# A change to a kernel

A Trainium2 kernel in raw Bass. Each change is traced through the code before it is run; then its result is given, and at the end why.

## The inputs

From the reference program:

~~~python
kernel_name = 'mk_gnn_preln_d4_gnn_r8_570dd1'
~~~

The reference program's inputs, by name, type and shape:

~~~text
x: float32 [6250, 64]
src: int32 [206250]
dst: int32 [206250]
edge_attr_32: float32 [206250, 32]
edge_attr_64: float32 [206250, 64]
L0_gnn_beta: float32 [1]
L1_gnn_eps: float32 [1]
L1_gnn_W1: float32 [64, 128]
L1_gnn_b1: float32 [128]
L1_gnn_gamma1: float32 [128]
L1_gnn_beta1: float32 [128]
L1_gnn_W2: float32 [128, 64]
L1_gnn_b2: float32 [64]
L1_gnn_gamma2: float32 [64]
L1_gnn_beta2: float32 [64]
L2_gnn_W_e: float32 [160, 64]
L2_gnn_b_e: float32 [64]
L2_gnn_W_v: float32 [128, 64]
L2_gnn_b_v: float32 [64]
~~~

## The kernel

This version passes the check below. Parts that the changes do not touch are left out, as marked.

~~~python
import numpy as np
import concourse.bass as bass
from concourse import mybir
from contextlib import ExitStack
F32 = mybir.dt.float32
I32 = mybir.dt.int32
I16 = mybir.dt.int16
ALU = mybir.AluOpType
ACT = mybir.ActivationFunctionType
AX = mybir.AxisListType
N, E, D = 6250, 206250, 64
D_EDGE = 32
P = 128
NT = -(-N // P)
NPAD = P * NT
# ... lines 16 to 21 stand in the diff
NO_NODE = 16384
MAX_PASSES = N // W + 1
BIG = 1.0e30
LN_EPS = BN_EPS = 1e-5
ROW0 = D + 2
# ... lines 27 to 33 stand in the diff
    with ctx:
        def sb(name, shape, dt=F32):
            return ctx.enter_context(nc.sbuf_tensor(name, shape, dt))
        def ps(name, shape):
            return ctx.enter_context(nc.psum_tensor(name, shape, F32))
        def sem(name):
            return ctx.enter_context(nc.semaphore(name))
        def dram(name, shape, dt=F32):
            return nc.dram_tensor(name, shape, dt, kind="Internal").ap()
        h0_rows = dram("h0_rows", (NPAD, ROW0))
        h_rows = [dram(f"h_rows{i}", (NPAD, D)) for i in range(3)]
        win_rows = [dram(f"win_rows{i}", (NROWS, D)) for i in range(2)]
# ... lines 46 to 52 stand in the diff
        arena = sb("arena", [P, NT * ST0])
        state = arena[:, :].rearrange("p (t f) -> p t f", f=ST0)
        cat = arena[:, 0:NT * 2 * D].rearrange("p (t f) -> p t f", f=2 * D)
        y1t = arena[:, 0:NPAD]
        hT = sb("hT", [P, NPAD])
        ident = sb("ident", [P, P])
        ones = sb("ones", [P, P])
        col = sb("col", [P, 8, NT])
        w1_sb = sb("w1_sb", [D, 2 * D])
        w2_sb = sb("w2_sb", [2 * D, D])
        wsd_sb = sb("wsd_sb", [D + 1, 2 * D])
        wv_sb = sb("wv_sb", [2 * D, D])
        bv_sb = sb("bv_sb", [P, D])
        par = sb("par", [P, 8])
# ... lines 67 to 73 stand in the diff
        base = sb("base", [1, C], I32)
# ... lines 75 to 82 stand in the diff
        lhs = sb("lhs", [W + D_EDGE, 2, EC])
        off_window = sb("off_window", [W, 2, EC])
# ... lines 85 to 94 stand in the diff
        ps_a = ps("ps_a", [P, 512])
        ps_b = ps("ps_b", [P, 512])
        banks = [ps_t[:, 4 * i:4 * i + 4, :].rearrange("p a b -> p (a b)") for i in range(4)]
        def iota_rows():
            return iota_row[:, 1, :].rearrange("p (o w) -> p o w", o=1).to_broadcast([P, G, W])
        def per_edge(a):
            return a.rearrange("p (g o) -> p g o", o=1).to_broadcast([P, G, W])
        def per_node(a):
            return a.rearrange("p (t o) -> p t o", o=1).to_broadcast([P, NT, D])
        def node_rows(table, width):
            return table[0:NPAD, 0:width].rearrange("(p t) f -> p t f", t=NT)
        s_load = sem("s_load")
        s_vec = sem("s_vec")
        s_act = sem("s_act")
        s_pool = sem("s_pool")
# ... lines 110 to 116 stand in the diff
            counts[which.name] = counts.get(which.name, 0) + by
            return counts.get(which.name, 0)
        def at(which):
            return counts.get(which.name, 0)
        def link(eng, ins):
            eng.wait_ge(s_vec, bump(s_vec, ins))
        with nc.Block() as block:
            @block.sync
            def _(sp):
                def load(dst, src):
                    bump(s_load, sp.dma_start(dst, src), 16)
                load(x[:, :, :], x_in.rearrange("(p t) f -> p t f", t=NT))
                load(src_sb[:, :], src_c)
                load(arena[:, 0:T].bitcast(I32), dst_c)
                load(hT[0:C, 0:EC].bitcast(I32), dst_r)
                with nc.allow_non_contiguous_dma("a value per partition"):
                    load(par[:, 0:1], b1.rearrange("(p o) -> p o", o=1))
                    load(par[:, 1:2], gamma1.rearrange("(p o) -> p o", o=1))
                    load(par[:, 2:3], beta1.rearrange("(p o) -> p o", o=1))
                    load(par[0:D, 3:4], b2.rearrange("(p o) -> p o", o=1))
                    load(par[0:D, 4:5], gamma2.rearrange("(p o) -> p o", o=1))
                    load(par[0:D, 5:6], beta2.rearrange("(p o) -> p o", o=1))
                    load(par[:, 6:7], beta.rearrange("(p o) -> p o", o=1).to_broadcast([P, 1]))
                    load(par[:, 7:8], eps.rearrange("(p o) -> p o", o=1).to_broadcast([P, 1]))
# ... lines 141 to 143 left out
                load(wsd_sb[0:D, D:2 * D], w_e[D + D_EDGE:2 * D + D_EDGE, :])
                load(wsd_sb[D:D + 1, D:2 * D], b_e.rearrange("(o f) -> o f", o=1))
                for j in range(2):
                    load(win[W:W + D_EDGE, j, :], w_e[D:D + D_EDGE, :])
                load(wv_sb[:, :], w_v)
                load(bv_sb[:, :], b_v.rearrange("(o f) -> o f", o=1).to_broadcast([P, D]))
            @block.gpsimd
            def _(pool):
                pool.memset(ident[:, :], 0.0).then_inc(s_pool, 1)
                pool.wait_ge(s_pool, 1)
                pool.affine_select(out=ident[:, :], in_=ident[:, :], compare_op=ALU.not_equal, fill=1.0,
                                   base=0, pattern=[[-1, P]], channel_multiplier=1).then_inc(s_pool, 1)
                pool.iota(iota_row[:, 0, :], pattern=[[1, W]], base=0, channel_multiplier=0,
                          allow_small_or_imprecise_dtypes=True).then_inc(s_pool, 1)
                pool.iota(iota_col[:, 0:1], pattern=[[0, 1]], base=0, channel_multiplier=1,
                          allow_small_or_imprecise_dtypes=True).then_inc(s_pool, 1)
                pool.wait_ge(s_pool, 4)
            @block.vector
# ... lines 162 to 168 stand in the diff
            @block.vector
            def _(dve):
                dst, dstf, real = hT[0:C, 0:EC].bitcast(I32), hT[0:C, 2048:2048 + EC], hT[0:C, 4096:4096 + EC]
                link(dve, dve.tensor_copy(dstf, dst))
                link(dve, dve.tensor_reduce(stat[0:C, 0:1], dstf, AX.X, ALU.min))
                link(dve, dve.tensor_scalar(real, dstf, float(N), None, ALU.is_lt))
                link(dve, dve.tensor_tensor(real, dstf, real, ALU.mult))
                link(dve, dve.tensor_reduce(stat[0:C, 2:3], real, AX.X, ALU.max))
                link(dve, dve.tensor_tensor(stat[0:C, 1:2], stat[0:C, 2:3], stat[0:C, 0:1], ALU.subtract))
                counts["spans known"] = at(s_vec)
                link(dve, dve.tensor_scalar(rel16[0:C, :], dstf, stat[0:C, 0:1], None, ALU.subtract))
                counts["rows relative"] = at(s_vec)
                dve.wait_ge(s_spans, 16)
                link(dve, dve.tensor_copy(base0[0:1, :], spans[0:1, :, 0]))
                link(dve, dve.tensor_reduce(stat[0:1, 4:5], spans[0:1, :, 1], AX.X, ALU.max))
# ... lines 184 to 186 left out
                link(dve, dve.tensor_scalar(passes[0:1, 1:2], passes[0:1, 0:1], 1.0, None, ALU.add))
                link(dve, dve.tensor_copy(dcol[:, 0:T], arena[:, 0:T].bitcast(I32)))
                link(dve, dve.tensor_tensor(
                    dcol[:, 0:T].rearrange("p (c g) -> p c g", g=G),
                    dcol[:, 0:T].rearrange("p (c g) -> p c g", g=G),
                    spans[:, :, 0:1].to_broadcast([P, C, G]), ALU.subtract))
            @block.sync
            def _(sp):
                sp.wait_ge(s_vec, counts["spans known"])
                sp.dma_start(span_d, stat[0:C, 0:2]).then_inc(s_store, 16)
                sp.wait_ge(s_store, 16)
                sp.dma_start(spans[:, :, :], span_d.rearrange("(o c) f -> o c f", o=1)
# ... lines 199 to 207 stand in the diff
                link(dve, dve.memset(arena[:, :], 0.0))
                link(dve, dve.memset(state[:, :, S_MAX:S_MAX + 1], -BIG))
                counts["zeroed"] = at(s_vec)
            @block.sync
            def _(sp):
                sp.wait_ge(s_vec, counts["zeroed"])
                bump(s_store, sp.dma_start(node_rows(state0, ST0), state), 16)
                bump(s_store, sp.dma_start(state0[NPAD:NROWS, :], state[:, 0, :]), 16)
                for table in sums + win_rows:
                    bump(s_store, sp.dma_start(node_rows(table, D), tmp[:, :, :]), 16)
                    bump(s_store, sp.dma_start(table[NPAD:NROWS, :], tmp[:, 0, :]), 16)
                sp.wait_ge(s_store, at(s_store))
        def layernorm_relu():
            mean, var = col[:, 0, :], col[:, 1, :]
            with nc.Block() as block:
                @block.vector
                def _(dve):
                    link(dve, dve.tensor_reduce(mean, x[:, :, :], AX.X, ALU.add))
                    link(dve, dve.tensor_scalar(mean, mean, 1.0 / D, None, ALU.mult))
                    link(dve, dve.tensor_tensor(h[:, :, :], x[:, :, :], per_node(mean), ALU.subtract))
                    link(dve, dve.tensor_tensor(tmp[:, :, :], h[:, :, :], h[:, :, :], ALU.mult))
                    link(dve, dve.tensor_reduce(var, tmp[:, :, :], AX.X, ALU.add))
                    link(dve, dve.tensor_scalar(var, var, 1.0 / D, LN_EPS, ALU.mult, ALU.add))
                    counts["variance"] = at(s_vec)
# ... lines 232 to 236 left out
                def _(act):
                    act.wait_ge(s_vec, counts["variance"])
                    bump(s_act, act.activation(var, var, ACT.Sqrt))
        def transpose_nodes(rows, width, to):
            first, done = at(s_pe), at(s_vec)
            by_node = to.rearrange("f (p t) -> f t p", t=NT)
            starts = list(range(0, NT, 4))
            with nc.Block() as block:
                @block.tensor
                def _(pe):
                    for n, t0 in enumerate(starts):
                        if n >= 2:
                            pe.wait_ge(s_vec, done + n - 1)
                        for t in range(t0, min(t0 + 4, NT)):
                            last = pe.transpose(banks[n % 2][0:width, (t - t0) * P:(t - t0 + 1) * P],
# ... lines 252 to 262 left out
        def project(weights, rows_in, to, bias, gamma, shift, width, stats):
            pe0, act0 = at(s_pe), at(s_act)
            mv, scale = bna[0:width, 0:2], bna[0:width, 2:3]
# ... lines 266 to 290 left out
            with nc.Block() as block:
                @block.vector
                def _(dve):
                    dve.wait_ge(s_act, at(s_act) + 1)
                    link(dve, dve.reciprocal(scale, scale))
                    link(dve, dve.tensor_tensor(scale, scale, gamma, ALU.mult))
                    link(dve, dve.tensor_tensor(bna[0:width, 3:4], mv[:, 0:1], scale, ALU.mult))
                    link(dve, dve.tensor_tensor(bna[0:width, 4:5], shift, bna[0:width, 3:4], ALU.subtract))
                    counts["affine"] = at(s_vec)
                @block.scalar
                def _(act):
                    bump(s_act, act.activation(scale, scale, ACT.Sqrt))
                    act.wait_ge(s_vec, counts["affine"])
                    bump(s_act, act.activation(to, to, ACT.Relu, scale=scale, bias=bna[0:width, 4:5]))
                    act.wait_ge(s_act, at(s_act))
        def store_rows(pairs):
            with nc.Block() as block:
                @block.sync
                def _(sp):
                    for table, rows in pairs:
                        bump(s_store, sp.dma_start(table, rows), 16)
                    sp.wait_ge(s_store, at(s_store))
        def load_rows(rows, table):
            with nc.Block() as block:
                @block.sync
                def _(sp):
# ... lines 317 to 326 stand in the diff
        def start_counts(eng, *names):
            for name in names:
                eng.sem_inc(e[name], START[name])
        def start_windows():
            with nc.Block() as block:
                @block.vector
                def _(dve):
                    bump(s_vec, dve.tensor_copy(base[:, :], base0[:, :]))
                    bump(s_vec, dve.tensor_copy(iota_row[:, 1, :], iota_row[:, 0, :]))
                    link(dve, dve.tensor_copy(iota_col[:, 1:2], iota_col[:, 0:1]))
        def next_windows():
            with nc.Block() as block:
                @block.vector
                def _(dve):
                    dve.tensor_scalar(base[:, :], base[:, :], float(W), float(N), ALU.add, ALU.min)
                    dve.tensor_scalar(iota_row[:, 1, :], iota_row[:, 1, :], float(W), None, ALU.add)
                    dve.tensor_scalar(iota_col[:, 1:2], iota_col[:, 1:2], float(W), None, ALU.add)
        def over_windows(one_pass):
            start_windows()
            n = nc.values_load(passes[0:1, 1:2], min_val=1, max_val=MAX_PASSES)
# ... lines 347 to 364 stand in the diff
                    for t in range(G):
                        pool.indirect_dma_start(
# ... lines 367 to 524 stand in the diff
        def sum_pass(table, total):
            with nc.Block() as block:
                @block.gpsimd
                def _(pool):
                    gather_chunks(pool, table, D)
# ... lines 530 to 553 stand in the diff
                            dve.tensor_tensor(st_out[:, 0:D], st_in[:, 0:D], ps_a[0:W, 0:D],
# ... lines 555 to 563 stand in the diff
            act.dma_start(st_in[:, 0:D], rows).then_inc(e["state"], 16)
            act.wait_ge(e["merged"], done("merged", k))
            act.dma_start(rows, st_out[:, 0:D]).then_inc(e["stored"], 16)
            act.wait_ge(e["stored"], k * 16 + 16)
        def message_pass():
            with nc.Block() as block:
                @block.gpsimd
                def _(pool):
# ... lines 572 to 622 stand in the diff
                            dve.tensor_tensor(weighted[:, :, :], g[:, j, :, 0:D], ps_x[:, 0:G, :],
                                              ALU.add).then_inc(e["score"], 1)
                            dve.wait_ge(e["state"], k * 16 + 16)
                            dve.wait_ge(e["summed"], done("summed", k))
                            dve.tensor_tensor(st_out[:, 0:D], st_in[:, 0:D], ps_a[0:W, 0:D],
# ... lines 628 to 636 stand in the diff
                            act.activation(weighted[:, :, :], weighted[:, :, :], ACT.Relu
                                           ).then_inc(e["p"], 1)
                            act.wait_ge(e["merged"], done("merged", k))
                            act.dma_start(rows, st_out[:, 0:D]).then_inc(e["stored"], 16)
                            act.wait_ge(e["stored"], k * 16 + 16)
        layernorm_relu()
        norm, inv = col[:, 0, :], col[:, 1, :]
        with nc.Block() as block:
            @block.vector
            def _(dve):
                link(dve, dve.tensor_tensor(tmp[:, :, :], h[:, :, :], h[:, :, :], ALU.mult))
                link(dve, dve.tensor_reduce(norm, tmp[:, :, :], AX.X, ALU.add))
                counts["squares"] = at(s_vec)
                link(dve, dve.tensor_copy(state[:, :, 0:D], h[:, :, :]))
                link(dve, dve.memset(state[:, :, D:D + 1], 1.0))
# ... lines 652 to 654 left out
                link(dve, dve.tensor_copy(state[:, :, D + 1:D + 2], col[:, 1, :].rearrange("p (t o) -> p t o", o=1)))
                link(dve, dve.tensor_tensor(tmp[:, :, :], h[:, :, :], per_node(inv), ALU.mult))
            @block.scalar
            def _(act):
                act.wait_ge(s_vec, counts["squares"])
                bump(s_act, act.activation(norm, norm, ACT.Sqrt))
        store_rows([(node_rows(h0_rows, ROW0), state[:, :, 0:ROW0]), (node_rows(win_rows[0], D), tmp[:, :, :])])
# ... lines 662 to 688 left out
        with nc.Block() as block:
# ... lines 690 to 693 left out
            def _(pe):
                for n, t0 in enumerate(starts):
                    if n >= 2:
                        pe.wait_ge(s_vec, vec0 + n - 1)
                    for t in range(t0, min(t0 + 8, NT)):
                        last = pe.transpose(banks[n % 2][:, (t - t0) * D:(t - t0 + 1) * D], by_node[:, t, :],
# ... lines 700 to 712 left out
        with nc.Block() as block:
# ... lines 714 to 718 left out
            def _(pe):
                pe.wait_ge(s_vec, vec0 + 1)
                for n, t0 in enumerate(starts):
                    if n >= 2:
                        pe.wait_ge(s_vec, vec0 + n)
                    for t in range(t0, min(t0 + 4, NT)):
                        last = pe.matmul(banks[n % 2][:, (t - t0) * P:(t - t0 + 1) * P], hT_nodes[:, t, :],
# ... lines 726 to 745 left out
        with nc.Block() as block:
# ... lines 747 to 750 left out
            def _(pe):
                for n, t0 in enumerate(starts):
                    if n >= 2:
                        pe.wait_ge(s_vec, vec0 + n - 1)
                    for t in range(t0, min(t0 + 8, NT)):
                        last = pe.matmul(banks[n % 2][:, (t - t0) * D:(t - t0 + 1) * D], cat_nodes[:, t, :],
# ... lines 757 to 772 left out
        with nc.Block() as block:
# ... lines 774 to 778 left out
            def _(sp):
                sp.wait_ge(s_vec, counts["x"])
                bump(s_store, sp.dma_start(out.rearrange("(p t) f -> p t f", t=NT), x[:, :, :]), 16)
                sp.wait_ge(s_store, at(s_store))
# ... lines 783 to 793 left out
def lay_out(inputs):
# ... lines 795 to 798 left out
    dst = edges(a["dst"].astype(np.int32), NO_NODE)
# ... lines 800 to 812 left out
~~~

## The check

Each version is built for the chip and then run in the instruction-level simulator with its race detector on. The run must end, and the outputs must be finite and agree with the reference within bounds. A version can fail by a data race, a semaphore race, a deadlock, NaN or inf, wrong values, a read of memory that it has not written, or a refusal by the build. The simulator fills memory that was never written with NaN and refuses most reads of bytes that still belong to an earlier tile.

## Change 1, to the kernel above

~~~diff
--- before.py
+++ after.py
@@ -16,6 +16,8 @@
 NROWS = NPAD + P
 G = 14
 C = -(-E // (P * G))
+NS = 4
+GROUPS = C // NS
 T = C * G
 EC = G * P
 W = 64
@@ -27,7 +29,7 @@
 ST0 = 2 * D + 3
 S_DEN, S_MAX, S_EA, S_DEG = D, D + 1, D + 2, 2 * D + 2
 NQ = -(-NPAD // 512)
-assert C % 2 == 0 and N + W <= NROWS
+assert C % NS == 0 and NS % 2 == 0 and N + W <= NROWS
 def gnn_layers(nc, x_in, src_c, dst_c, dst_r, ea32_t, ea64_c, beta, eps, w1, b1, gamma1, beta1,
                w2, b2, gamma2, beta2, w_e, b_e, w_v, b_v, out):
     ctx = ExitStack()
@@ -46,7 +48,7 @@
         state0 = dram("state0", (NROWS, ST0))
         sums = [dram(f"sums{i}", (NROWS, D)) for i in range(3)]
         span_d = dram("span_d", (C, 2))
-        rel_rows = dram("rel_rows", (C + 1, EC), I16)
+        rel_rows = dram("rel_rows", (C, EC), I16)
         x = sb("x", [P, NT, D])
         h = sb("h", [P, NT, D])
         tmp = sb("tmp", [P, NT, D])
@@ -67,7 +69,7 @@
         bn1 = sb("bn1", [P, NQ, 6])
         bna = sb("bna", [P, 8])
         src_sb = sb("src_sb", [P, T], I32)
-        dcol = sb("dcol", [P, T + G])
+        dcol = sb("dcol", [P, T])
         iota_row = sb("iota_row", [P, 2, W])
         iota_col = sb("iota_col", [P, 2])
         base0 = sb("base0", [1, C], I32)
@@ -75,8 +77,8 @@
         spans = sb("spans", [P, C, 2])
         stat = sb("stat", [P, 8])
         passes = sb("passes", [1, 2], I32)
-        idx = sb("idx", [P, 2, G], I32)
-        g = sb("g", [P, 2, G, ROW0])
+        idx = sb("idx", [P, NS, G], I32)
+        g = sb("g", [P, NS, G, ROW0])
         onehot = sb("onehot", [P, 2, G, W])
         weighted = sb("weighted", [P, G, W])
         product = sb("product", [P, G, W])
@@ -85,10 +87,10 @@
         drow = sb("drow", [W, 2, EC], I16)
         ea = sb("ea", [P, 2, G, D + 1])
         win = sb("win", [W + D_EDGE, 2, D])
-        sc = sb("sc", [P, 4, G])
+        sc = sb("sc", [P, 2, 4, G])
         st_in = sb("st_in", [W, ST0])
         st_out = sb("st_out", [W, ST0])
-        mrg = sb("mrg", [W, 8])
+        mrg = sb("mrg", [W, 2, 8])
         rel16 = weighted[:, :, :].rearrange("p g w -> p (g w)").bitcast(I16)[:, 0:EC]
         ps_x = ps("ps_x", [P, 16, W])
         ps_t = ps("ps_t", [P, 16, P])
@@ -110,7 +112,6 @@
         s_pe = sem("s_pe")
         s_store = sem("s_store")
         s_spans = sem("s_spans")
-        d_step = sem("d_step")
         counts = {}
         def bump(which, ins, by=1):
             ins.then_inc(which, by)
@@ -162,7 +163,6 @@
             def _(dve):
                 dve.memset(ea[:, :, :, D:D + 1], 1.0)
                 dve.memset(wsd_sb[D:D + 1, 0:D], 0.0)
-                dve.memset(dcol[:, T:T + G], float(NO_NODE))
                 link(dve, dve.memset(tmp[:, :, :], 0.0))
                 dve.wait_ge(s_load, at(s_load))
         with nc.Block() as block:
@@ -199,9 +199,8 @@
                              .to_broadcast([P, C, 2])).then_inc(s_spans, 16)
                 sp.wait_ge(s_vec, counts["rows relative"])
                 sp.dma_start(rel_rows[0:C, :], rel16[0:C, :]).then_inc(s_store, 16)
-                sp.dma_start(rel_rows[C:C + 1, :], rel16[0:1, :]).then_inc(s_store, 16)
-                sp.wait_ge(s_store, 48)
-                counts[s_store.name] = 48
+                sp.wait_ge(s_store, 32)
+                counts[s_store.name] = 32
         with nc.Block() as block:
             @block.vector
             def _(dve):
@@ -317,10 +316,10 @@
                     bump(s_load, sp.dma_start(rows, table), 16)
                     sp.wait_ge(s_load, at(s_load))
         e = {name: sem("e_" + name) for name in (
-            "idx", "gathering", "reducing", "loading", "product", "columns", "rows0", "rows1", "rel0", "rel1", "attr0", "attr1", "win0", "win1", "hot", "dst",
+            "idx", "gathering", "reducing", "loading", "product", "columns", "dot", "new_top", "scaled", "spreading", "rows0", "rows1", "rows2", "rows3", "rel0", "rel1", "attr0", "attr1", "win0", "win1", "hot", "dst",
             "score", "spread", "top", "topped", "lowered", "p", "weighted", "summed", "attr_summed",
             "state", "pair", "scales", "merged", "stored")}
-        START = {"hot": 2, "dst": 2, "summed": 2, "attr_summed": 2,
+        START = {"hot": 2, "dst": 2, "summed": 4, "attr_summed": 2, "topped": 2,
                  "lowered": 1, "merged": 1, "top": 1, "score": 1, "product": 1}
         def done(name, k):
             return k + 1 + START.get(name, 0)
@@ -347,18 +346,16 @@
             with nc.Fori(0, n):
                 nc.gpsimd.dma_reset()
                 nc.all_engine_barrier()
-                for s in [*e.values(), d_step]:
+                for s in e.values():
                     nc.sync.sem_clear(s)
                 nc.all_engine_barrier()
                 one_pass()
                 next_windows()
-        def chunks(eng):
-            return eng.Fori(0, C // 2)
         def gather_chunks(pool, table, width):
-            with pool.Fori(0, C // 2) as i:
-                for j in range(2):
-                    k = i * 2 + j
-                    pool.wait_ge(e["summed"], done("summed", k - 2))
+            with pool.Fori(0, GROUPS) as i:
+                for j in range(NS):
+                    k = i * NS + j
+                    pool.wait_ge(e["summed"], done("summed", k - NS))
                     pool.tensor_copy(idx[:, j, :], src_sb[:, bass.ds(k * G, G)]).then_inc(e["idx"], 1)
                     pool.wait_ge(e["idx"], k + 1)
                     pool.sem_inc(e["gathering"], 1)
@@ -367,158 +364,178 @@
                             g[:, j, t, 0:width], None, table,
                             bass.IndirectOffsetOnAxis(ap=idx[:, j, t:t + 1], axis=0)
                         ).then_inc(e[f"rows{j}"], 16)
-            for j in range(2):
-                pool.wait_ge(e[f"rows{j}"], C // 2 * G * 16)
+            for j in range(NS):
+                pool.wait_ge(e[f"rows{j}"], GROUPS * G * 16)
         def window_of(eng, k):
             return eng.value_load(base[0:1, bass.ds(k, 1)], min_val=0, max_val=N)
         def attention_pass():
+            def loads(i, j):
+                return i * (NS * 8) + j // 2 * 16 + 16
+            def over_chunks(eng, step):
+                with eng.Fori(0, GROUPS - 1) as i:
+                    for j in range(NS):
+                        step(i, j, True)
+                for j in range(NS):
+                    step(GROUPS - 1, j, j < NS - 1)
             with nc.Block() as block:
                 @block.gpsimd
                 def _(pool):
                     gather_chunks(pool, h0_rows, ROW0)
                 @block.sync
                 def _(sp):
-                    def load_rel(k, j):
-                        sp.dma_start(drow[:, j, :], rel_rows[bass.ds(k, 1), :]
-                                     .to_broadcast([W, EC])).then_inc(e[f"rel{j}"], 16)
-                    with sp.Fori(0, C // 2) as i:
-                        for j in range(2):
-                            k = i * 2 + j
+                    with sp.Fori(0, GROUPS) as i:
+                        for j in range(NS):
+                            k, s = i * NS + j, j % 2
                             window = window_of(sp, k)
                             sp.wait_ge(e["hot"], done("hot", k - 2))
                             sp.sem_inc(e["loading"], 1)
-                            load_rel(k, j)
+                            sp.dma_start(drow[:, s, :], rel_rows[bass.ds(k, 1), :]
+                                         .to_broadcast([W, EC])).then_inc(e[f"rel{s}"], 16)
                             sp.wait_ge(e["dst"], done("dst", k - 2))
                             sp.sem_inc(e["loading"], 1)
-                            sp.dma_start(win[0:W, j, :], win_rows[0][bass.ds(window, W), :]
-                                         ).then_inc(e[f"win{j}"], 16)
+                            sp.dma_start(win[0:W, s, :], win_rows[0][bass.ds(window, W), :]
+                                         ).then_inc(e[f"win{s}"], 16)
                             sp.wait_ge(e["attr_summed"], done("attr_summed", k - 2))
                             sp.sem_inc(e["loading"], 1)
-                            sp.dma_start(ea[:, j, :, 0:D], ea64_c[bass.ds(k, 1), :, :, :]
-                                         .rearrange("o p g f -> (o p) g f")).then_inc(e[f"attr{j}"], 16)
-                    sp.wait_ge(e["hot"], done("hot", C - 2))
-                    load_rel(C, 0)
+                            sp.dma_start(ea[:, s, :, 0:D], ea64_c[bass.ds(k, 1), :, :, :]
+                                         .rearrange("o p g f -> (o p) g f")).then_inc(e[f"attr{s}"], 16)
                 @block.tensor
                 def _(pe):
-                    start_counts(pe, "dst", "summed", "attr_summed")
-                    def spread_rows(k, j, loaded):
+                    start_counts(pe, "dst", "summed", "attr_summed", "topped")
+                    def spread_rows(i, j):
+                        k, s = i * NS + j, j % 2
                         pe.wait_ge(e["hot"], done("hot", k))
-                        pe.wait_ge(e[f"win{j}"], loaded)
+                        pe.wait_ge(e[f"win{s}"], loads(i, j))
                         pe.wait_ge(e["product"], done("product", k - 1))
                         for t in range(G):
-                            last = pe.matmul(ps_x[:, t, :], lhs[0:W, j, t * P:(t + 1) * P],
-                                             win[0:W, j, :], start=True, stop=True)
+                            last = pe.matmul(ps_x[:, t, :], lhs[0:W, s, t * P:(t + 1) * P],
+                                             win[0:W, s, :], start=True, stop=True)
                         last.then_inc(e["dst"], 1)
-                    def rest(k, j, attributes, ahead):
+                    def spread_scores(i, j):
+                        k, s = i * NS + j, j % 2
+                        pe.wait_ge(e["top"], done("top", k - 1))
                         pe.wait_ge(e["score"], done("score", k))
-                        pe.wait_ge(e["top"], done("top", k - 1))
+                        pe.sem_inc(e["spreading"], 1)
                         for t in range(G):
-                            last = pe.transpose(ps_t[0:W, t, :], sc[:, 0, t:t + 1].to_broadcast([P, W]),
+                            last = pe.transpose(ps_t[0:W, t, :], sc[:, s, 0, t:t + 1].to_broadcast([P, W]),
                                                 ident[:, :])
                         last.then_inc(e["spread"], 1)
-                        if ahead is not None:
-                            spread_rows(k + 1, 1 - j, ahead)
+                    def step(i, j, more):
+                        k, s = i * NS + j, j % 2
+                        if more:
+                            spread_rows(i + (j + 1) // NS, (j + 1) % NS)
+                        pe.wait_ge(e["merged"], done("merged", k - 1))
                         pe.wait_ge(e["top"], done("top", k))
                         for t in range(G):
-                            last = pe.matmul(ps_a[:, P + t:P + t + 1], lhs[0:W, j, t * P:(t + 1) * P],
-                                             mrg[:, 0:1], start=True, stop=True)
+                            last = pe.matmul(ps_a[:, P + t:P + t + 1], lhs[0:W, s, t * P:(t + 1) * P],
+                                             mrg[:, s, 0:1], start=True, stop=True)
                         last.then_inc(e["topped"], 1)
                         pe.wait_ge(e["columns"], k + 1)
-                        pe.wait_ge(e[f"attr{j}"], attributes)
-                        pe.wait_ge(e["merged"], done("merged", k - 1))
+                        pe.wait_ge(e[f"attr{s}"], loads(i, j))
                         for t in range(G):
-                            last = pe.matmul(ps_b[0:W, 0:D + 1], onehot[:, j, t, :], ea[:, j, t, :],
+                            last = pe.matmul(ps_b[0:W, 0:D + 1], onehot[:, s, t, :], ea[:, s, t, :],
                                              start=(t == 0), stop=(t == G - 1))
                         last.then_inc(e["attr_summed"], 1)
+                        if more:
+                            spread_scores(i + (j + 1) // NS, (j + 1) % NS)
                         pe.wait_ge(e["weighted"], k + 1)
                         for t in range(G):
                             last = pe.matmul(ps_a[0:W, 0:D + 1], weighted[:, t, :], g[:, j, t, 0:D + 1],
                                              start=(t == 0), stop=(t == G - 1))
                         last.then_inc(e["summed"], 1)
-                    spread_rows(0, 0, 16)
-                    with pe.Fori(0, C // 2 - 1) as i:
-                        rest(i * 2, 0, i * 16 + 16, i * 16 + 16)
-                        rest(i * 2 + 1, 1, i * 16 + 16, i * 16 + 32)
-                    rest(C - 2, 0, C // 2 * 16, C // 2 * 16)
-                    rest(C - 1, 1, C // 2 * 16, None)
+                    spread_rows(0, 0)
+                    spread_scores(0, 0)
+                    over_chunks(pe, step)
                 @block.vector
                 def _(dve):
                     start_counts(dve, "hot", "lowered", "merged", "top", "score", "product")
-                    def one_hots(k, j, loaded):
-                        dve.wait_ge(e["summed"], done("summed", k - 2))
+                    def one_hots(i, j):
+                        k, s = i * NS + j, j % 2
+                        dve.wait_ge(e["topped"], done("topped", k - 2))
+                        dve.wait_ge(e[f"rel{s}"], loads(i, j))
+                        dve.tensor_scalar(lhs[0:W, s, :], drow[:, s, :], iota_col[0:W, 1:2], None,
+                                          ALU.is_equal)
+                        dve.tensor_scalar(off_window[:, s, :], drow[:, s, :], iota_col[0:W, 1:2], -BIG,
+                                          ALU.not_equal, ALU.mult).then_inc(e["hot"], 1)
+                    def scores(i, j):
+                        k, s = i * NS + j, j % 2
+                        dve.wait_ge(e[f"rows{j}"], i * (16 * G) + 16 * G)
+                        dve.wait_ge(e["dst"], done("dst", k))
+                        dve.tensor_tensor(product[:, :, :], g[:, j, :, 0:D], ps_x[:, 0:G, :],
+                                          ALU.mult).then_inc(e["product"], 1)
+                        dve.wait_ge(e["product"], done("product", k))
+                        dve.tensor_reduce(sc[:, s, 1, :], product[:, :, :], AX.X, ALU.add
+                                          ).then_inc(e["dot"], 1)
+                        dve.wait_ge(e["dot"], k + 1)
+                        dve.scalar_tensor_tensor(sc[:, s, 0, :], sc[:, s, 1, :], par[:, 6:7],
+                                                 g[:, j, :, D + 1], ALU.mult, ALU.mult
+                                                 ).then_inc(e["score"], 1)
+                    def maxima(i, j):
+                        k, s = i * NS + j, j % 2
+                        dve.wait_ge(e["spread"], k + 1)
+                        dve.sem_inc(e["reducing"], 1)
+                        dve.tensor_tensor_reduce(
+                            out=off_window[:, s, :].rearrange("w (g p) -> w g p", p=P),
+                            in0=ps_t[0:W, 0:G, :],
+                            in1=off_window[:, s, :].rearrange("w (g p) -> w g p", p=P),
+                            scale=1.0, scalar=-BIG, op0=ALU.add, op1=ALU.max,
+                            accum_out=mrg[:, s, 0:1]).then_inc(e["top"], 1)
+                    def step(i, j, more):
+                        k, s = i * NS + j, j % 2
+                        i1, j1 = i + (j + 1) // NS, (j + 1) % NS
                         dve.wait_ge(e["attr_summed"], done("attr_summed", k - 2))
-                        dve.wait_ge(e[f"rel{j}"], loaded)
-                        dve.tensor_scalar(lhs[0:W, j, :], drow[:, j, :], iota_col[0:W, 1:2], None,
-                                          ALU.is_equal)
-                        dve.tensor_scalar(off_window[:, j, :], drow[:, j, :], iota_col[0:W, 1:2], -BIG,
-                                          ALU.not_equal, ALU.mult).then_inc(e["hot"], 1)
-                    def columns(k, j):
-                        dve.tensor_tensor(onehot[:, j, :, :], per_edge(dcol[:, bass.ds(k * G, G)]),
+                        dve.tensor_tensor(onehot[:, s, :, :], per_edge(dcol[:, bass.ds(k * G, G)]),
                                           iota_rows(), ALU.is_equal).then_inc(e["columns"], 1)
-                    one_hots(0, 0, 16)
-                    columns(0, 0)
-                    with dve.Fori(0, C // 2) as i:
-                        for j in range(2):
-                            k = i * 2 + j
-                            dve.wait_ge(e[f"rows{j}"], i * (16 * G) + 16 * G)
-                            dve.wait_ge(e["dst"], done("dst", k))
-                            dve.tensor_tensor(product[:, :, :], g[:, j, :, 0:D], ps_x[:, 0:G, :],
-                                              ALU.mult).then_inc(e["product"], 1)
-                            dve.wait_ge(e["product"], done("product", k))
-                            dve.tensor_reduce(sc[:, 1, :], product[:, :, :], AX.X, ALU.add
-                                              ).then_inc(d_step, 1)
-                            dve.wait_ge(d_step, k * 3 + 1)
-                            dve.scalar_tensor_tensor(sc[:, 0, :], sc[:, 1, :], par[:, 6:7], g[:, j, :, D + 1],
-                                                     ALU.mult, ALU.mult).then_inc(e["score"], 1)
-                            one_hots(k + 1, 1 - j, i * 16 + 16 * (1 + j))
-                            dve.wait_ge(e["spread"], k + 1)
-                            dve.sem_inc(e["reducing"], 1)
-                            dve.tensor_tensor_reduce(
-                                out=off_window[:, j, :].rearrange("w (g p) -> w g p", p=P),
-                                in0=ps_t[0:W, 0:G, :],
-                                in1=off_window[:, j, :].rearrange("w (g p) -> w g p", p=P),
-                                scale=1.0, scalar=-BIG, op0=ALU.add, op1=ALU.max,
-                                accum_out=mrg[:, 0:1]).then_inc(e["top"], 1)
-                            dve.wait_ge(e["state"], k * 16 + 16)
-                            dve.wait_ge(e["top"], done("top", k))
-                            dve.tensor_tensor(mrg[:, 1:2], mrg[:, 0:1], st_in[:, S_MAX:S_MAX + 1],
-                                              ALU.max).then_inc(d_step, 1)
-                            dve.wait_ge(d_step, k * 3 + 2)
-                            dve.tensor_tensor(mrg[:, 2:3], st_in[:, S_MAX:S_MAX + 1], mrg[:, 1:2],
-                                              ALU.subtract)
-                            dve.tensor_tensor(mrg[:, 3:4], mrg[:, 0:1], mrg[:, 1:2],
-                                              ALU.subtract).then_inc(e["pair"], 1)
-                            columns(k + 1, 1 - j)
-                            dve.wait_ge(e["topped"], k + 1)
-                            dve.tensor_tensor(sc[:, 2, :], sc[:, 0, :], ps_a[:, P:P + G],
-                                              ALU.subtract).then_inc(e["lowered"], 1)
-                            dve.wait_ge(e["p"], k + 1)
-                            dve.tensor_tensor(weighted[:, :, :], onehot[:, j, :, :], per_edge(sc[:, 3, :]),
-                                              ALU.mult).then_inc(e["weighted"], 1)
-                            dve.wait_ge(e["scales"], k + 1)
-                            dve.tensor_scalar(st_out[:, 0:D + 1], st_in[:, 0:D + 1], mrg[:, 4:5], None,
-                                              ALU.mult).then_inc(d_step, 1)
-                            dve.tensor_copy(st_out[:, S_MAX:S_MAX + 1], mrg[:, 1:2])
-                            dve.wait_ge(e["attr_summed"], done("attr_summed", k))
-                            dve.tensor_tensor(st_out[:, S_EA:ST0], st_in[:, S_EA:ST0],
-                                              ps_b[0:W, 0:D + 1], ALU.add)
-                            dve.wait_ge(e["summed"], done("summed", k))
-                            dve.wait_ge(d_step, k * 3 + 3)
-                            dve.scalar_tensor_tensor(st_out[:, 0:D + 1], ps_a[0:W, 0:D + 1], mrg[:, 5:6],
-                                                     st_out[:, 0:D + 1], ALU.mult, ALU.add
-                                                     ).then_inc(e["merged"], 1)
+                        dve.wait_ge(e["state"], k * 16 + 16)
+                        dve.wait_ge(e["top"], done("top", k))
+                        dve.tensor_tensor(mrg[:, s, 1:2], mrg[:, s, 0:1], st_in[:, S_MAX:S_MAX + 1],
+                                          ALU.max).then_inc(e["new_top"], 1)
+                        dve.wait_ge(e["new_top"], k + 1)
+                        dve.tensor_tensor(mrg[:, s, 2:3], st_in[:, S_MAX:S_MAX + 1], mrg[:, s, 1:2],
+                                          ALU.subtract)
+                        dve.tensor_tensor(mrg[:, s, 3:4], mrg[:, s, 0:1], mrg[:, s, 1:2],
+                                          ALU.subtract).then_inc(e["pair"], 1)
+                        dve.wait_ge(e["topped"], done("topped", k))
+                        dve.tensor_tensor(sc[:, s, 2, :], sc[:, s, 0, :], ps_a[:, P:P + G],
+                                          ALU.subtract).then_inc(e["lowered"], 1)
+                        if more:
+                            scores(i1, j1)
+                        dve.wait_ge(e["summed"], done("summed", k - 1))
+                        dve.wait_ge(e["p"], k + 1)
+                        dve.tensor_tensor(weighted[:, :, :], onehot[:, s, :, :], per_edge(sc[:, s, 3, :]),
+                                          ALU.mult).then_inc(e["weighted"], 1)
+                        if more:
+                            maxima(i1, j1)
+                        if more and not (type(i) is int and j == NS - 2):
+                            one_hots(i + (j + 2) // NS, (j + 2) % NS)
+                        dve.wait_ge(e["scales"], k + 1)
+                        dve.tensor_scalar(st_out[:, 0:D + 1], st_in[:, 0:D + 1], mrg[:, s, 4:5], None,
+                                          ALU.mult).then_inc(e["scaled"], 1)
+                        dve.tensor_copy(st_out[:, S_MAX:S_MAX + 1], mrg[:, s, 1:2])
+                        dve.wait_ge(e["attr_summed"], done("attr_summed", k))
+                        dve.tensor_tensor(st_out[:, S_EA:ST0], st_in[:, S_EA:ST0],
+                                          ps_b[0:W, 0:D + 1], ALU.add)
+                        dve.wait_ge(e["summed"], done("summed", k))
+                        dve.wait_ge(e["scaled"], k + 1)
+                        dve.scalar_tensor_tensor(st_out[:, 0:D + 1], ps_a[0:W, 0:D + 1], mrg[:, s, 5:6],
+                                                 st_out[:, 0:D + 1], ALU.mult, ALU.add
+                                                 ).then_inc(e["merged"], 1)
+                    one_hots(0, 0)
+                    one_hots(0, 1)
+                    scores(0, 0)
+                    maxima(0, 0)
+                    over_chunks(dve, step)
                 @block.scalar
                 def _(act):
-                    with act.Fori(0, C // 2) as i:
-                        for j in range(2):
-                            k = i * 2 + j
-                            window = window_of(act, k)
-                            rows = state0[bass.ds(window, W), :]
+                    with act.Fori(0, GROUPS) as i:
+                        for j in range(NS):
+                            k, s = i * NS + j, j % 2
+                            rows = state0[bass.ds(window_of(act, k), W), :]
                             act.dma_start(st_in[:, :], rows).then_inc(e["state"], 16)
                             act.wait_ge(e["pair"], k + 1)
-                            act.activation(mrg[:, 4:6], mrg[:, 2:4], ACT.Exp).then_inc(e["scales"], 1)
+                            act.activation(mrg[:, s, 4:6], mrg[:, s, 2:4], ACT.Exp).then_inc(e["scales"], 1)
                             act.wait_ge(e["lowered"], done("lowered", k))
-                            act.activation(sc[:, 3, :], sc[:, 2, :], ACT.Exp).then_inc(e["p"], 1)
+                            act.activation(sc[:, s, 3, :], sc[:, s, 2, :], ACT.Exp).then_inc(e["p"], 1)
                             act.wait_ge(e["merged"], done("merged", k))
                             act.dma_start(rows, st_out[:, :]).then_inc(e["stored"], 16)
                             act.wait_ge(e["stored"], k * 16 + 16)
@@ -530,24 +547,24 @@
                 @block.tensor
                 def _(pe):
                     start_counts(pe, "summed")
-                    with pe.Fori(0, C // 2) as i:
-                        for j in range(2):
-                            k = i * 2 + j
+                    with pe.Fori(0, GROUPS) as i:
+                        for j in range(NS):
+                            k = i * NS + j
                             pe.wait_ge(e["hot"], done("hot", k))
                             pe.wait_ge(e[f"rows{j}"], i * (16 * G) + 16 * G)
                             pe.wait_ge(e["merged"], done("merged", k - 1))
                             for t in range(G):
-                                last = pe.matmul(ps_a[0:W, 0:D], onehot[:, j, t, :], g[:, j, t, 0:D],
+                                last = pe.matmul(ps_a[0:W, 0:D], onehot[:, j % 2, t, :], g[:, j, t, 0:D],
                                                  start=(t == 0), stop=(t == G - 1))
                             last.then_inc(e["summed"], 1)
                 @block.vector
                 def _(dve):
                     start_counts(dve, "hot", "merged")
-                    with dve.Fori(0, C // 2) as i:
-                        for j in range(2):
-                            k = i * 2 + j
+                    with dve.Fori(0, GROUPS) as i:
+                        for j in range(NS):
+                            k = i * NS + j
                             dve.wait_ge(e["summed"], done("summed", k - 1))
-                            dve.tensor_tensor(onehot[:, j, :, :], per_edge(dcol[:, bass.ds(k * G, G)]),
+                            dve.tensor_tensor(onehot[:, j % 2, :, :], per_edge(dcol[:, bass.ds(k * G, G)]),
                                               iota_rows(), ALU.is_equal).then_inc(e["hot"], 1)
                             dve.wait_ge(e["state"], k * 16 + 16)
                             dve.wait_ge(e["summed"], done("summed", k))
@@ -555,9 +572,9 @@
                                               ALU.add).then_inc(e["merged"], 1)
                 @block.scalar
                 def _(act):
-                    with act.Fori(0, C // 2) as i:
-                        for j in range(2):
-                            k = i * 2 + j
+                    with act.Fori(0, GROUPS) as i:
+                        for j in range(NS):
+                            k = i * NS + j
                             add_window(act, total, k)
         def add_window(act, total, k):
             rows = total[bass.ds(window_of(act, k), W), :]
@@ -572,51 +589,51 @@
                     gather_chunks(pool, h_rows[1], D)
                 @block.sync
                 def _(sp):
-                    with sp.Fori(0, C // 2) as i:
-                        for j in range(2):
-                            k = i * 2 + j
+                    with sp.Fori(0, GROUPS) as i:
+                        for j in range(NS):
+                            k = i * NS + j
                             window = window_of(sp, k)
                             sp.wait_ge(e["hot"], done("hot", k - 2))
                             sp.sem_inc(e["loading"], 1)
-                            sp.dma_start(drow[:, j, :], rel_rows[bass.ds(k, 1), :]
-                                         .to_broadcast([W, EC])).then_inc(e[f"rel{j}"], 16)
+                            sp.dma_start(drow[:, j % 2, :], rel_rows[bass.ds(k, 1), :]
+                                         .to_broadcast([W, EC])).then_inc(e[f"rel{j % 2}"], 16)
                             sp.wait_ge(e["dst"], done("dst", k - 2))
                             sp.sem_inc(e["loading"], 1)
-                            sp.dma_start(lhs[W:W + D_EDGE, j, :], ea32_t[:, bass.ds(k * EC, EC)]
-                                         ).then_inc(e[f"attr{j}"], 16)
-                            sp.dma_start(win[0:W, j, :], win_rows[1][bass.ds(window, W), :]
-                                         ).then_inc(e[f"win{j}"], 16)
+                            sp.dma_start(lhs[W:W + D_EDGE, j % 2, :], ea32_t[:, bass.ds(k * EC, EC)]
+                                         ).then_inc(e[f"attr{j % 2}"], 16)
+                            sp.dma_start(win[0:W, j % 2, :], win_rows[1][bass.ds(window, W), :]
+                                         ).then_inc(e[f"win{j % 2}"], 16)
                 @block.tensor
                 def _(pe):
                     start_counts(pe, "dst", "summed")
-                    with pe.Fori(0, C // 2) as i:
-                        for j in range(2):
-                            k = i * 2 + j
+                    with pe.Fori(0, GROUPS) as i:
+                        for j in range(NS):
+                            k = i * NS + j
                             pe.wait_ge(e["hot"], done("hot", k))
-                            pe.wait_ge(e[f"attr{j}"], i * 16 + 16)
-                            pe.wait_ge(e[f"win{j}"], i * 16 + 16)
+                            pe.wait_ge(e[f"attr{j % 2}"], i * (NS * 8) + j // 2 * 16 + 16)
+                            pe.wait_ge(e[f"win{j % 2}"], i * (NS * 8) + j // 2 * 16 + 16)
                             pe.wait_ge(e["score"], done("score", k - 1))
                             for t in range(G):
-                                last = pe.matmul(ps_x[:, t, :], lhs[:, j, t * P:(t + 1) * P],
-                                                 win[:, j, :], start=True, stop=True)
+                                last = pe.matmul(ps_x[:, t, :], lhs[:, j % 2, t * P:(t + 1) * P],
+                                                 win[:, j % 2, :], start=True, stop=True)
                             last.then_inc(e["dst"], 1)
                             pe.wait_ge(e["p"], k + 1)
                             pe.wait_ge(e["merged"], done("merged", k - 1))
                             for t in range(G):
-                                last = pe.matmul(ps_a[0:W, 0:D], onehot[:, j, t, :], weighted[:, t, :],
+                                last = pe.matmul(ps_a[0:W, 0:D], onehot[:, j % 2, t, :], weighted[:, t, :],
                                                  start=(t == 0), stop=(t == G - 1))
                             last.then_inc(e["summed"], 1)
                 @block.vector
                 def _(dve):
                     start_counts(dve, "hot", "merged", "score")
-                    with dve.Fori(0, C // 2) as i:
-                        for j in range(2):
-                            k = i * 2 + j
+                    with dve.Fori(0, GROUPS) as i:
+                        for j in range(NS):
+                            k = i * NS + j
                             dve.wait_ge(e["summed"], done("summed", k - 1))
-                            dve.tensor_tensor(onehot[:, j, :, :], per_edge(dcol[:, bass.ds(k * G, G)]),
+                            dve.tensor_tensor(onehot[:, j % 2, :, :], per_edge(dcol[:, bass.ds(k * G, G)]),
                                               iota_rows(), ALU.is_equal)
-                            dve.wait_ge(e[f"rel{j}"], i * 16 + 16)
-                            dve.tensor_scalar(lhs[0:W, j, :], drow[:, j, :], iota_col[0:W, 1:2], None,
+                            dve.wait_ge(e[f"rel{j % 2}"], i * (NS * 8) + j // 2 * 16 + 16)
+                            dve.tensor_scalar(lhs[0:W, j % 2, :], drow[:, j % 2, :], iota_col[0:W, 1:2], None,
                                               ALU.is_equal).then_inc(e["hot"], 1)
                             dve.wait_ge(e[f"rows{j}"], i * (16 * G) + 16 * G)
                             dve.wait_ge(e["dst"], done("dst", k))
@@ -628,9 +645,9 @@
                                               ALU.add).then_inc(e["merged"], 1)
                 @block.scalar
                 def _(act):
-                    with act.Fori(0, C // 2) as i:
-                        for j in range(2):
-                            k = i * 2 + j
+                    with act.Fori(0, GROUPS) as i:
+                        for j in range(NS):
+                            k = i * NS + j
                             rows = sums[1][bass.ds(window_of(act, k), W), :]
                             act.dma_start(st_in[:, 0:D], rows).then_inc(e["state"], 16)
                             act.wait_ge(e["score"], done("score", k))
~~~

### Trace

**1. The hunks in order.**
- `NS = 4`, `GROUPS = C // NS`; the assert is widened.
- `rel_rows` and `dcol` lose their spare row and columns.
- `idx` and `g` get four slots; `sc` and `mrg` get two.
- `d_step`, the `dcol` tail memset and the second `rel_rows` store go; `s_store` target becomes 32.
- New semaphores `dot`, `new_top`, `scaled`, `spreading`, `rows2`, `rows3`; `START` has `summed` 4, `topped` 2.
- `gather_chunks` waits on `summed` k-4.
- `attention_pass`: sync, tensor, vector and scalar streams are re-pipelined; `ps_x`, `ps_t`, `ps_a`, `ps_b` are touched.
- `sum_pass` and `message_pass`: loops over `GROUPS`, two-slot buffers indexed `j % 2`.

**2. Numbers.** P·G = 1792, C = 116 (115·1792 = 206080 < E), GROUPS = 29, NROWS = 6400 ≥ 6314. The assert holds. `s_store`: `span_d` 16 plus `rel_rows` 16 is 32, and the first store was waited for at 16 before the second issues. `loads(i, j)` = 32i + 16(j//2) + 16: k=0 gives 16, k=2 gives 32, k=5 gives 48, k=115 gives 928 = 58·16. That is one load per second chunk on each slot.

**3. Space.** Per partition: `g` grows by 2·14·66·4 = 7392 B, `idx` by 112, `sc` by 224, `mrg` by 32. Printed buffers: `x`, `h`, `tmp` 37632; `arena` 25676; `hT` 25088; `src_sb` and `dcol` 12992; `g` 14784; `onehot` 7168; `weighted` and `product` 7168; `lhs` and `off_window` 28672; `drow` 7168; `ea` 7280; small ones under 8000. The total is about 182000 B. The Trainium skill, "SBUF — State Buffer", gives about 208 KiB usable, so the margin exceeds 25 KiB.

**4. Shrunk buffers.** `one_hots(i + (j + 2) // NS, ...)` is skipped for the int group at j=2 (k=114) and, with `more` false, at j=3. The last call is chunk 115 from k=113. `rel_rows` is read at k ≤ 115 and `dcol` up to column 1624 = T. Nothing reads the removed parts.

**5. Can the attention pipeline stall?** Engine orders for step k:
- PE: `spread_rows(k+1)`, wait `merged` k-1 and `top` k, topped(k), attr_summed(k), `spread_scores(k+1)`, summed(k).
- DVE: columns(k), pair(k), lowered(k), `scores(k+1)`, weighted(k), `maxima(k+1)`, `one_hots(k+2)`, merged(k).

k=0: `spread_rows(1)` needs `hot` ≥ 4 (start 2, two prologue calls) and `product` ≥ 2 (prologue `scores`). `merged` ≥ 1 is the start. `top` ≥ 2 comes from the prologue `maxima`. DVE gets `topped` ≥ 3, then `scores(1)` needs `dst` ≥ 4, already given. `spread_scores(1)` needs `score` ≥ 3, and `maxima(1)` needs `spread` ≥ 2, which PE issues before it waits for `weighted`. `one_hots(2)` needs `topped` ≥ 3 and `rel0` ≥ 32, whose load needs only `hot` ≥ 3.

General k: `win` load k+1 needs `dst` k-1. The sync queue before it needs `attr_summed` k-2, from an earlier PE step. The gather of k+1 needs `summed` k-3. At k=115 the `more` parts drop on both engines alike. No cycle appears.

**6. Gather slots.** `done("summed", k - NS)` = k+1 with start 4: k=0 to 3 pass at once, k=4 needs 5, summed(0). DVE's reads of `g[:, j]` end with `score`, which PE awaited in `spread_scores` before that matmul group. PE's read of `g` follows `weighted`, issued after DVE waited on `rows{j}`. `idx[:, j]` is rewritten only after summed(k-4), which follows the full `rows{j}` count 16·G·i of that earlier chunk, with i the group of chunk k. Each slot has its own semaphore.

**7. `lhs[s]` and `off_window[s]` in `one_hots`.** The old waits on `summed` and `attr_summed` k-2 are replaced by `dve.wait_ge(e["topped"], done("topped", k - 2))`. PE reads `lhs[s]` in `spread_rows(k-2)` and in the topped matmuls. The Trainium skill, "PSUM — Partial Sum Buffer", states that matmuls start and complete in program order, so `topped` covers both. `off_window[s]` was last read and written by `maxima(k-2)`, and DVE waited `top` k-2 earlier in the same step. The `lhs` write carries no increment; `hot` rides on the next instruction of the same FIFO queue.

**8. Bank `ps_a`.** Do the topped matmuls meet DVE's merged read of `ps_a[0:W, 0:D + 1]`? `pe.wait_ge(e["merged"], done("merged", k - 1))` now stands before them, which closes it. DVE's read of `ps_a[:, P:P + G]` is lowered(k); summed(k) waits `weighted`, which waits `p`, which waits `lowered`. The summed group starts with `start=(t == 0)` and no other matmul enters that bank inside it. `ps_b` is written after the same `merged` wait, and its DVE read precedes the instruction that raises `merged`.

**9. `ps_x` and `ps_t`.** `spread_rows(k)` waits `product` k-1, the only reader. `spread_scores(k)` waits `top` k-1, raised by `maxima(k-1)`, and `maxima(k)` waits `spread`. Both alternate strictly.

**10. `sc` and `mrg` slots.** `sc[:, s, 0]` of chunk k+1 overwrites chunk k-1. Its readers were PE's transposes (`spread`, awaited in `maxima`) and lowered(k-1), chained back through `p` ≥ k. `sc[:, s, 2]` is rewritten after `p` k-2. `sc[:, s, 3]` is written by ACT after `lowered` k, behind weighted(k-2). `maxima(k+1)` writes `mrg[:, 1-s, 0:1]`, read by topped(k-1), awaited, and by pair(k-1), chained through `scales`. ACT writes `mrg[:, s, 4:6]` after `merged` k-1. Every column is written before its first read.

**11. Same-engine neighbours.** The Trainium skill, "VectorE: DVE Perf Modes", warns that a same-engine read after write needs a semaphore. `product`, `dot`, `new_top`, `scaled` and `top` each guard one with count k+1 or `done`. lowered(k) reads `sc[:, s, 0]`; DVE's wait on `topped` k chains through PE's wait on `score` k. `product` is rewritten after `dot`. `weighted` has the new wait on `summed` k-1. `onehot[s]` waits `attr_summed` k-2, and its DVE reader weighted(k-2) lies behind `summed`. `st_out` is rewritten after `state` k, issued after `stored` k-1.

**12. DMA semaphores shared by chunks.** Can load k+2 fill the count awaited for load k? `rel` k+2 waits `hot` k, `win` waits `dst` k, `attr` waits `attr_summed` k; each follows the consumer's wait. The last loads are all consumed, so none is in flight at the clear.

**13. Other passes.** With start 4, `done("summed", k - 1)` = k+4 and `done("summed", k)` = k+5 shift together. `onehot[:, j % 2]` waits summed(k-1). In `message_pass`, `lhs[0:W]` of chunk k follows summed(k-1), later than dst(k-2) on PE. The load counts match step 2.

**14. Forecast.** No stall, overrun or unordered access was found. The riskiest new access is `one_hots(k+2)` rewriting `lhs` and `off_window` early, closed by the `topped` wait and the earlier `top` wait; next is the topped write into `ps_a`, closed by the `merged` wait. A race in a chain traced transitively is the residual risk. The version is expected to pass.

Verdict before the run: it passes the check (chance of passing: 66 in 100).

### Result

The version passed the check.

## Why change 1 passed

A near version failed with a data race:

~~~text
PsumBankConflict: PSUM bank conflict (core 0): PE WRITE(ps_a) and the earlier DVE READ(ps_a) both use PSUM bank 6, partitions 0-31, and nothing orders them: the earlier instruction is DVE instruction #65 and engine PE is only synchronized with DVE instructions through #61.
[cut]
~~~

From that version to this one:

~~~diff
--- before.py
+++ after.py
@@ -425,4 +425,5 @@
                         if more:
                             spread_rows(i + (j + 1) // NS, (j + 1) % NS)
+                        pe.wait_ge(e["merged"], done("merged", k - 1))
                         pe.wait_ge(e["top"], done("top", k))
                         for t in range(G):
@@ -432,5 +433,4 @@
                         pe.wait_ge(e["columns"], k + 1)
                         pe.wait_ge(e[f"attr{s}"], loads(i, j))
-                        pe.wait_ge(e["merged"], done("merged", k - 1))
                         for t in range(G):
                             last = pe.matmul(ps_b[0:W, 0:D + 1], onehot[:, s, t, :], ea[:, s, t, :],
~~~

The weakest place is bank `ps_a`, which two uses share. The topped matmuls write `ps_a[:, P + t:P + t + 1]` (columns 128 to 141). DVE's last instruction of the previous chunk reads `ps_a[0:W, 0:D + 1]` (columns 0 to 64). The PSUM page cited in step 7 gives the rule: two engines must not use one bank and quadrant at once, even at disjoint columns. The message applies the same rule.

Before the change, the wait on `top` k was enough, because DVE raised it after the merged read of chunk k-1. Now `maxima(i1, j1)` is issued before that read, so `top` no longer covers it. The line that holds is `pe.wait_ge(e["merged"], done("merged", k - 1))`, placed ahead of the topped matmuls.

The near version has that wait only before the `ps_b` group. PE's latest knowledge of DVE then comes from the `hot` wait in `spread_rows`. Four DVE instructions follow `one_hots`: the scaling, the copy, the `ps_b` add and the merged read. That matches the gap from #61 to #65, and DVE's only other read of `ps_a` in `attention_pass`, the one that raises `lowered`, comes before `one_hots`. So the unordered read is the `scalar_tensor_tensor` that raises `merged`. On a chip the skill page gives `PSUM_COLLISION` and wrong reads for an overlap (not run).

The trace in hindsight. Step 8 decided it: it asked whether the topped matmuls meet DVE's merged read and closed on the `merged` wait. It did not say why `top` stopped covering that read, and step 14 ranked this place second.

Step 3 has one false figure: "small ones under 8000". The small printed buffers add to 9472 B, so the total is 183100 B. The margin is about 29,700 B and the step's finding stands.

Step 7 let `hot` cover the `lhs` write by queue order alone. The race detector accepted that and the chains of steps 10 and 11; the pass settles them for the simulator only.

To carry over. When a pipeline change moves the instruction that raises a semaphore earlier in its engine's stream, list what the wait on it used to cover by program order. For PSUM, check each matmul write against the last read of the same bank by another engine, even at disjoint columns.
